# A change to a kernel

A Trainium2 kernel in Tile. Each change is traced through the code before it is run; then its result is given, and at the end why.

## The inputs

The reference program's inputs, by name, type and shape:

~~~text
x: float32 [2708, 512]
adj: float32 [2708, 2708]
L1_gnn_Wks: float32 [8, 512, 64]
L1_gnn_Wqs: float32 [8, 512, 64]
L1_gnn_Wvs: float32 [8, 512, 64]
L1_gnn_Wo: float32 [8, 64, 512]
L2_gnn_W1: float32 [512, 512]
L2_gnn_b1: float32 [512]
L2_gnn_W3: float32 [512, 512]
L2_gnn_b3: float32 [512]
L2_gnn_Wf: float32 [512, 512]
L2_gnn_bf: float32 [512]
L3_gnn_W: float32 [512, 512]
L3_gnn_b: float32 [512]
~~~

## The kernel

This version passes the check below. Parts that the changes do not touch are left out, as marked.

~~~python
from contextlib import ExitStack
from functools import partial
import concourse.bass as bass
import concourse.tile as tile
from concourse import mybir
from concourse.masks import make_identity
from concourse._compat import with_exitstack
FP = mybir.dt.float32
FR = mybir.dt.float32r
BF = mybir.dt.bfloat16
HF = mybir.dt.float16
U32 = mybir.dt.uint32
# ... lines 13 to 17 left out
PSUM = bass.MemoryType.PSUM
DRAM = bass.MemoryType.DRAM
P = 128
LN_EPS = 1e-5
NORM_EPS = 1e-12
MASK_SCALE = 1e16
# ... lines 24 to 27 left out
DENSE = 6
LEAD = 3
HEAD = 3
WHOLE = (6, 6, 6, 6, 6, 6, 4, 4, 4, 4, 4, 4, 3, 3, 3, 4, 4, 4, 3, 3, 3, 0)
CHUNKS = (0, 10, 9, 8, 7, 7, 7, 7, 7, 6, 6, 6, 6, 6, 6, 5, 5, 5, 5, 5, 5, 2)
# ... lines 33 to 52 left out
):
    nc = tc.nc
    N, D = x.shape
    H, _, DK = wk_d.shape
    NT = (N + P - 1) // P
    NFULL = N // P
    TAIL = N - NFULL * P
# ... lines 60 to 62 left out
    UNIT = 4
    assert N % UNIT == 0
    assert all(CHUNKS[m] + NCD <= max(CHUNKS) + 1 for m in range(DENSE, NFULL))
    NCH = 8 * ((max(CHUNKS) + 7) // 8)
    NCA = max(CHUNKS)
    NCL = max(CHUNKS[LEAD:])
    def rows(t):
        return min(P, N - t * P)
    def dense_of(m):
        return WHOLE[m]
    def alone(m):
        return DENSE <= m < NFULL
    const = ctx.enter_context(tc.tile_pool(name="const", bufs=1))
    dram = ctx.enter_context(tc.tile_pool(name="dram", bufs=1, space=DRAM))
    ident = const.tile([P, P], FP, name="ident")
    make_identity(nc, ident)
    ones = const.tile([P, P], FP, name="ones")
    nc.gpsimd.memset(ones, 1.0)
    eps = const.tile([P, 1], FP, name="eps")
    nc.gpsimd.memset(eps, LN_EPS)
    x1 = [dram.tile([P, D], FP, name=f"x1_{t}") for t in range(NT)]
    x2 = [dram.tile([P, D], FP, name=f"x2_{t}") for t in range(NT)]
    hid = dram.tile([N + 1, D], FP, name="hid")
    hidr = dram.tile([N + 1 - HEAD * P, D], FP, name="hidr")
    y = dram.tile([N, D], FP, name="y")
    h0d = dram.tile([N + 1, D], FP, name="h0d")
    g1d = dram.tile([N + 1, D], FP, name="g1d")
    g2d = dram.tile([N + 1, D], FP, name="g2d")
    listed = [dram.tile([P, max(CHUNKS[m], 1), rows(m)], FP, name=f"lst_{m}") for m in range(NT)]
    nonzero = [
        dram.tile([P, dense_of(m) + CHUNKS[m], rows(m)], U8, name=f"nz_{m}") for m in range(NT)
    ]
    GROUP, QUAD = 3, P // 4
    NGROUP = (NT + GROUP - 1) // GROUP
    WIDE, LOW = (N - HEAD * P) // 4, DENSE * P // 2
    assert N % 4 == 0 and BLK < WIDE < BLK + P and LOW + P <= BLK
    def layout(g):
        first = (dense_of(g * GROUP) if g < NT // GROUP else DENSE) * P
# ... lines 101 to 110 stand in the diff
    idx_g = const.tile([P, NT - 1, NCH], U32, name="idx_g")
    def index_g(m):
        return idx_g[:, m - 1, :]
    rdeg = const.tile([P, NT], FP, name="rdeg")
    diag_c, self_w = (const.tile([P, NT], FP, name=name) for name in ("diag_c", "self_w"))
    nc.gpsimd.memset(diag_c, 0.0)
    ones_b = const.tile([P, 1], BF, name="ones_b")
    nc.gpsimd.memset(ones_b, 1.0)
    adj_units = bass.AP(adj_t.tensor, 0, [[UNIT, N * N // UNIT], [1, UNIT]])
# ... lines 120 to 128 left out
    def load_w(pool, src, name, first=None):
        w = pool.tile([P, NCD, D], FP, name=name)
        if first:
            first(w)
        nc.sync.dma_start(out=w, in_=src.rearrange("(c p) k -> p c k", p=P))
        return w
    def norm(pool, xt, n, dst, func=AF.Identity, keep=None):
# ... lines 136 to 140 left out
        nc.scalar.activation(rstd[:n], mv[:n, 1:2], AF.Sqrt, bias=eps[:n])
        nc.vector.reciprocal(rstd[:n], rstd[:n])
        shift = keep[1] if keep else pool.tile([P, 1], FP, name="shift")
        nc.vector.tensor_scalar(
            shift[:n], mv[:n, 0:1], rstd[:n], -1.0, op0=ALU.mult, op1=ALU.mult
        )
        nc.scalar.activation(dst[:n], xt[:n], func, scale=rstd[:n], bias=shift[:n])
    def transpose_relu(psum, hn, n, dst):
        pt = psum.tile([P, NCD, P], FP, name="pt")
        for c in range(NCD):
            nc.tensor.transpose(pt[:, c, :n], hn[:n, c * P : (c + 1) * P], ident[:n, :n])
        nc.scalar.activation(dst, pt[:, :, :n], AF.Relu)
    def split_b(hi, lo, s, v, scale=1.0):
        nc.scalar.activation(hi, v, AF.Copy, scale=UP * scale)
        if scale == 1.0:
            nc.vector.tensor_tensor(lo, v, hi.bitcast(FP), ALU.subtract)
        else:
            nc.vector.scalar_tensor_tensor(
                lo, v, scale, hi.bitcast(FP), op0=ALU.mult, op1=ALU.subtract
            )
        nc.vector.scalar_tensor_tensor(
            s, lo.bitcast(FP), SHIFT, hi.bitcast(FP), op0=ALU.mult, op1=ALU.add
        )
        nc.scalar.activation(lo, lo.bitcast(FP), AF.Copy, scale=-SHIFT)
    def split_w(pool, raw, tag, first=None):
        w = [pool.tile([P, NCD, D], FR, name=f"{tag}{i}") for i in range(3)]
        for c in range(NCD):
            if first:
                first(w[0][:, c, :])
# ... lines 170 to 173 left out
    with tc.tile_pool(name="l0_slab", bufs=2) as slabs, tc.tile_pool(
        name="l0_h", bufs=1
    ) as hp, tc.tile_pool(name="l0_w", bufs=2) as wp, tc.tile_pool(
        name="l0_acc", bufs=2, space=PSUM
    ) as ps_acc, tc.tile_pool(name="l0_small", bufs=1, space=PSUM) as ps_small, tc.tile_pool(
        name="l0_list", bufs=3, space=PSUM
    ) as ps_list, tc.tile_pool(name="l0_tr", bufs=1, space=PSUM) as ps_tr, tc.tile_pool(
        name="l0_y", bufs=1, space=PSUM
    ) as ps_y:
        zero = wp.tile([1, D], FP, name="xt", bufs=3)
        nc.gpsimd.memset(zero, 0.0)
        for gd in (h0d, g1d, g2d, hid):
# ... lines 186 to 191 stand in the diff
            nc.gpsimd.memset(counts[:, i, i : i + 1], 1.0)
        ahead_of = hp.tile([P, P], FP, name="ahead_of")
        nc.vector.memset(ahead_of, 0.0)
        for d in range(QUAD, P, QUAD):
            nc.vector.tensor_add(ahead_of[:, d:], ahead_of[:, d:], ident[:, : P - d])
        off_diag = hp.tile([P, P], BF, name="off_diag")
        nc.vector.tensor_scalar(off_diag, ident, -1.0, 1.0, op0=ALU.mult, op1=ALU.add)
        kept = hp.tile([P, 2, NT], FP, name="kept")
        diag = hp.tile([P, NT], FP, name="diag")
        nc.vector.memset(diag, 0.0)
        place_i = hp.tile([P, NCH], I32, name="place_i")
        nc.gpsimd.iota(place_i, pattern=[[P, NCH]], base=1, channel_multiplier=1)
        places = hp.tile([P, NCH], FP, name="places")
        nc.vector.tensor_copy(places, place_i)
        pending, pending_c = [], []
        def in_slab():
            return slabs.tile([P, N], FP, name="ar", bufs=3).bitcast(HF)
        def count(masks):
            ms = list(masks)
            r, g = len(ms), NGROUP if ms[0] == 0 else ms[0] // GROUP
            first, wide, low = layout(g)
            lows, wides = (ps_list.tile([P, BLK], FP, name="list") for _ in range(2))
            def fill(bank, at, b, c0, w):
                for i, m in enumerate(ms):
                    n = rows(m)
                    nc.tensor.matmul(
                        bank[b * QUAD : (b + 1) * QUAD, at : at + w],
                        counts[:n, m % GROUP, :],
# ... lines 220 to 223 left out
            near_w = min(wide, BLK)
            for b in range(4):
                fill(wides, 0, b, first + b * wide, near_w)
                if wide > BLK:
                    fill(lows, LOW, b, first + b * wide + BLK, wide - BLK)
            for b in range(2):
                fill(lows, 0, b, b * low, low)
            t = hp.tile([P, WIDE], BF, name="counts4")[:, :wide]
            nc.scalar.copy(t[:, :near_w], wides[:, :near_w])
            if wide > BLK:
                nc.scalar.copy(t[:, BLK:], lows[:, LOW : LOW + wide - BLK])
            tl = hp.tile([P, LOW], BF, name="counts2")[: 2 * QUAD, :low]
            nc.scalar.copy(tl, lows[: 2 * QUAD, :low])
            for dst, src in ((cnt_l[g, : 2 * QUAD, :low], tl), (cnt_b[g, :, :wide], t)):
# ... lines 238 to 241 left out
        def degrees():
            total = in_slab()[: (NGROUP + 1) * GROUP, :N].bitcast(BF)
            for g in range(NGROUP + 1):
                load_counts(g, GROUP, total[g * GROUP : (g + 1) * GROUP])
            deg = ps_list.tile([P, NT], FP, name="list")
            for t in range(NT):
                n = rows(t)
                nc.tensor.matmul(
                    deg[:n, t : t + 1],
                    total[:, t * P : t * P + n],
                    ones_b[: (NGROUP + 1) * GROUP],
# ... lines 253 to 255 left out
            has = wp.tile([P, NT], FP, name="has", bufs=1)
            nc.vector.tensor_scalar(has, diag, 0.0, None, op0=ALU.not_equal)
            nc.vector.tensor_tensor(rdeg[:, :NFULL], deg[:, :NFULL], has[:, :NFULL], ALU.add)
            nc.vector.reciprocal(rdeg[:, :NFULL], rdeg[:, :NFULL])
            if TAIL:
                nc.vector.reciprocal(rdeg[:TAIL, NFULL:], deg[:TAIL, NFULL:])
            nc.vector.scalar_tensor_tensor(
                self_w[:, :NFULL],
                diag_c[:, :NFULL],
                0.0,
                rdeg[:, :NFULL],
                op0=ALU.not_equal,
                op1=ALU.mult,
            )
            nc.vector.tensor_scalar_mul(diag_c, diag_c, EPS12)
        def load_counts(g, r, dst):
            behind_w, wide, low = layout(g)
            for num, w, first, src in ((2, low, 0, cnt_l), (4, wide, behind_w, cnt_b)):
                nc.sync.dma_start(
                    out=dst[:, first : first + num * w].rearrange("i (b w) -> i b w", b=num),
                    in_=src[g, : num * QUAD, :w].rearrange("(b i) w -> i b w", b=num)[:r],
# ... lines 277 to 283 stand in the diff
            )
            ahead = ps_list.tile([P, BLK], FP, name="list")
# ... lines 286 to 292 stand in the diff
            r = m % GROUP + 1
            first = dense_of(m) * P
            total = both[QUAD : QUAD + r, :N].bitcast(BF)
            rank = both[:r, :N]
            load_counts(m // GROUP, r, total)
            nc.vector.tensor_scalar_min(rank[:, first:], total[:, first:], 1.0)
# ... lines 299 to 337 stand in the diff
                c = slice(c0, c0 + 8)
                at = wp.tile([P, 8], U32, name="found")
                nc.vector.max_index(at, want[:, c], ranks)
                nc.vector.tensor_scalar(
                    index_g(m)[:, c],
                    at,
                    float(N - first),
                    float(first),
# ... lines 346 to 370 stand in the diff
            for t in ts:
                h0[t] = hp.tile([P, D], FP, name=f"h{t}")
                nc.sync.dma_start(out=h0[t][: rows(t)], in_=x[span(t)])
        def norm_h0(ts):
            for t in ts:
                n = rows(t)
                keep = [kept[:, i, t : t + 1] for i in range(2)]
                norm(wp, h0[t], n, h0[t], AF.Relu, keep)
# ... lines 379 to 387 left out
        def value_weights():
            wvo = hp.tile([P, NCD, D], FP, name="wvo")
            wvt = wset.tile([P, NCD, D], FP, name="wa2")
            for r in range(NCD):
                pt = ps_tr.tile([P, NCD, P], FP, name="pt")
                for c in range(NCD):
                    for k in range(0, P, DK):
                        head = wv[:, (r * P + k) // DK, c, :]
                        nc.tensor.matmul(
                            pt[k : k + DK, c, :], head, ident, start=True, stop=True
# ... lines 398 to 414 left out
        def score_bound(last):
            sq = hp.tile([P, 2], FP, name="sq")
            for i, wqk in enumerate(scores):
                behind(sq[:1, i : i + 1], last)
                nc.scalar.activation(wqk, wqk, AF.Square, accum_out=sq[:, i : i + 1])
            tot = ps_small.tile([P, P], FP, name="rb")
            nc.tensor.matmul(tot[:, :2], ones, sq, start=True, stop=True)
            nc.scalar.copy(sq, tot[:, :2])
            nc.vector.tensor_mul(sq[:, 0:1], sq[:, 0:1], sq[:, 1:2])
            limit = (SCORE_MAX * float(DK) ** 0.5 / D) ** 2
            over = bad[:1, BAD_BOUND : BAD_BOUND + 1]
            nc.vector.tensor_scalar(over, sq[:1, 0:1], limit, None, op0=ALU.is_lt)
            nc.vector.tensor_scalar(over, over, -1.0, 1.0, op0=ALU.mult, op1=ALU.add)
        FIRST = list(range(LEAD, LEAD + GROUP))
        ZERO = list(range(LEAD))
        LATE = FIRST + ZERO
        masks, row, slab = {}, {}, {}
        def load_slab(m):
            n = rows(m)
            if m in slab:
# ... lines 435 to 469 stand in the diff
                picked = wp.tile([P, P], FP, name="dg")
                d = diag[:, m : m + 1]
                nc.vector.scalar_tensor_tensor(
                    picked, ar[:, cols], 1.0, ident, op0=ALU.mult, op1=ALU.mult, accum_out=d
                )
                others = ps_list.tile([P, BLK], FP, name="list")
                nc.tensor.matmul(others[:, :1], sgn[:, cols], ones_b, start=True, stop=True)
                nc.vector.scalar_tensor_tensor(
                    diag_c[:, m : m + 1], others[:, :1], 0.0, d, op0=ALU.is_equal, op1=ALU.mult
                )
            masks[m], row[m] = sgn, (rn, deg, cnt)
        def row_sum(m):
            n = rows(m)
            ar = slab[m]
            rn, deg, cnt = row[m]
            rsum = wp.tile([P, 1], FP, name="rsum")
            nc.scalar.activation(ar[:n], ar[:n], AF.Copy, accum_out=rsum[:n])
            nc.vector.scalar_tensor_tensor(
                deg[:n], cnt[:n], rn[:n], rsum[:n], op0=ALU.mult, op1=ALU.add
            )
            nc.vector.reciprocal(deg[:n], deg[:n])
        def attended(m):
            n = rows(m)
# ... lines 493 to 509 stand in the diff
            for c0 in range(0, num, NCL):
                k = min(NCL, num - c0)
                ac = slabs.tile([P, NCL, P], FP, name="ac", bufs=3)
                for c in range(k):
                    nc.gpsimd.indirect_dma_start(
# ... lines 515 to 520 stand in the diff
                    )
                if m < LEAD:
                    nc.gpsimd.dma_start(out=listed[m][:, c0 : c0 + k], in_=ac[:, :k, :n])
            gathers[m] = ac[:, :k, :n]
        def gather_rows(m):
            gs = []
            for c in range(CHUNKS[m]):
                g = hp.tile([P, D], FP, name=f"h{DENSE + gather_slot[0] % NGG}")
# ... lines 529 to 541 left out
        tiles_r = list(range(DENSE, NFULL))
        in_order = [list(range(t, min(t + PIECE0, NFULL))) for t in range(0, NFULL, PIECE0)]
        dense_last = [tiles_r[i : i + PIECE0] for i in range(0, len(tiles_r), PIECE0)]
        if TAIL:
            in_order.append([NFULL])
            dense_last.append([NFULL])
# ... lines 548 to 551 left out
            at = slabs.tile([P, PIECE0, P], FP, name="at", bufs=3)
            nc.sync.dma_start(
                out=at[:k, : len(ts), :n],
                in_=adj_t[
                    ts[0] * P : ts[0] * P + k * len(ts), m * P : m * P + n
                ].rearrange("(t p) m -> p t m", p=k),
            )
            return at, k
# ... lines 560 to 569 stand in the diff
                    a,
                    0.0,
                    rb[:k, :n].unsqueeze(1).to_broadcast([k, num, n]),
                    op0=ALU.is_gt,
                    op1=ALU.mult,
                )
                nc.vector.tensor_tensor(inc, inc, a, ALU.add)
            pairs = []
            if m >= LEAD:
                ts = tiles_d[: dense_of(m)]
# ... lines 580 to 582 left out
            for ts in pieces:
                at, k = blocks.pop(m) if m in blocks else load_block(m, ts)
                d = (slice(0, k), slice(0, len(ts)), slice(0, n))
                inc = slabs.tile([P, PIECE0, P], FP, name="inc", bufs=3)
                add_head(inc[d], at[d], k, len(ts))
                pairs += [(inc[:k, i, :n], h0[t][:k]) for i, t in enumerate(ts)]
            if alone(m):
                c = diag_c[:, m : m + 1]
                by = wp.tile([P, 3], FP, name="by")
# ... lines 592 to 598 stand in the diff
                ac, gs = gathers.pop(m)
                pending.append(lambda: nc.sync.dma_start(out=listed[m], in_=ac))
                inc = slabs.tile([P, NCL, P], FP, name="incl")[:, : CHUNKS[m], :n]
                add_head(inc, ac, P, CHUNKS[m])
                nc.vector.tensor_tensor(
                    ac[:1, 0, :1], ac[:1, 0, :1], inc[:1, 0, :1], ALU.min
                )
                pairs += [(inc[:, c, :], g) for c, g in enumerate(gs)]
            return pairs
        order_n = ZERO[:1] + FIRST + ZERO[1:] + list(range(LEAD + GROUP, NT))
        normed, near, far = [0], [LEAD], [LEAD]
        listable = set()
        todo = []
        def do_next(num=1):
            for job in todo[:num]:
# ... lines 614 to 618 left out
            del todo[:num]
            if todo and todo[0].func is search and todo[0].args[0] not in ranks_of:
                load_ranks(todo[0].args[0])
        def stats_to(m):
            while normed[0] <= order_n.index(m):
# ... lines 624 to 630 left out
                if t == 0 or t % GROUP == GROUP - 1 or t >= NT - 2:
                    last_block = count(masks)
                    if t not in ZERO:
                        if dense_of(t):
# ... lines 635 to 641 left out
                if t in LATE:
                    slab.pop(t)
# ... lines 644 to 646 left out
        def gathers_to(m):
# ... lines 648 to 650 left out
            while far[0] <= min(m, near[0] - 1):
                gather_rows(far[0])
                far[0] += 1
        def after(m, hn):
# ... lines 655 to 659 left out
            hT = hTs.pop(m)
# ... lines 661 to 702 left out
        for m in range(NT):
# ... lines 704 to 706 left out
            if m + 2 < NT and m + 2 >= LEAD and dense_of(m + 2):
                blocks[m + 2] = load_block(m + 2, tiles_d[: min(dense_of(m + 2), PIECE0)])
# ... lines 709 to 712 left out
            pairs = incs.pop(m)
# ... lines 714 to 724 left out
            if m:
                after(m - 1, hns.pop(m - 1))
            xt = xs.pop(m)
            nc.vector.scalar_tensor_tensor(
                xt[:n], acc[:n], row.pop(m)[1][:n], xt[:n], op0=ALU.mult, op1=ALU.add
# ... lines 730 to 738 left out
            if 0 <= step < len(LATE):
                load_slab(LATE[step])
            if 0 < step <= len(LATE):
                count_signs(LATE[step - 1], xt[:1, :1])
                attended(LATE[step - 1])
# ... lines 744 to 751 left out
                for t in range(1, LEAD):
                    gather_adj(t)
            if m == NT // 2 + 3:
                wr = load_w(wset, w1_d, "wr", lambda w: behind(w[:1, 0, :1], xt[:1, :1]))
            if m == NT // 2 + 5:
                w1 = split_w(
                    wset, wr, "wa", lambda w: behind(w[:1, :1], xt[:1, :1])
# ... lines 759 to 769 stand in the diff
    wp = short.enter_context(tc.tile_pool(name="wp", bufs=2))
    ps_a = short.enter_context(tc.tile_pool(name="ps_a", bufs=2, space=PSUM))
    ps_t = short.enter_context(tc.tile_pool(name="ps_t", bufs=2, space=PSUM))
    ps_p = short.enter_context(tc.tile_pool(name="ps_p", bufs=1, space=PSUM))
    NGG = 8
    NSLOT = NT - 2
    order_m = list(range(NFULL))
    if TAIL:
        order_m.insert(NFULL // 2, NFULL)
    order_2 = order_m[:1] + order_m[HEAD:] + order_m[1:HEAD]
    x3_last = dram.tile([P, D], FP, name="x3_last")
# ... lines 781 to 786 left out
    def sum_banks(dst, main, mixed, n):
        nc.scalar.activation(dst[:n], main[:n], AF.Copy, scale=1.0 - EPS12)
        nc.vector.scalar_tensor_tensor(
            dst[:n], mixed[:n], EPS12, dst[:n], op0=ALU.mult, op1=ALU.add
# ... lines 791 to 798 left out
    def relu_parts(v, n):
        pt = ps_t.tile([P, NCD, P], FP, name="pt")
        for c in range(NCD):
            turn(
                nc.tensor.transpose(pt[:, c, :n], v[:n, c * P : (c + 1) * P], ident[:n, :n])
            )
        hi, lo, s = (
            wp.tile([P, NCD, P], FR, name=f"v_{part}") for part in ("hi", "lo", "s")
        )
        d = (slice(None), slice(None), slice(0, n))
        nc.scalar.activation(hi[d], pt[d], AF.Relu, scale=UP)
        nc.vector.scalar_tensor_tensor(
            lo[d], pt[d], 0.0, hi[d].bitcast(FP), op0=ALU.max, op1=ALU.subtract
        )
        nc.vector.scalar_tensor_tensor(
            s[d], lo[d].bitcast(FP), SHIFT, hi[d].bitcast(FP), op0=ALU.mult, op1=ALU.add
        )
        return hi, lo, s
    def project3(parts, n, w, pool=None, names=("main", "mixed")):
# ... lines 818 to 820 left out
        for acc, a, b, first, last in (
# ... lines 822 to 824 left out
        ):
            for c in range(NCD):
                turn(
                    nc.tensor.matmul(
# ... lines 829 to 831 left out
                        start=first and c == 0,
# ... lines 833 to 838 left out
    others = [list(range(t, min(t + PIECE, NFULL))) for t in range(DENSE, NFULL, PIECE)]
    if TAIL:
        others.append([NFULL])
# ... lines 842 to 851 left out
    def load_listed(m):
        both = ap.tile([P, NCA + 1, P], FP, name="ac")
        ac = both[:, : CHUNKS[m], : rows(m)]
        nc.sync.dma_start(out=ac, in_=listed[m])
        return ac, both[:, -NCD:, :].rearrange("p c k -> p (c k)")
    def gather(m, gd, gs=None):
        gs = gs or [gathered() for _ in range(CHUNKS[m])]
        for c in range(CHUNKS[m]):
# ... lines 860 to 868 left out
    def aggregate(m, parts, shifted, gd, marked, bias):
        n = rows(m)
        whole, num = dense_of(m), CHUNKS[m]
        if marked:
            nz = ap.tile([P, NMARK, P], U8, name="nz", bufs=3)
            def mark(i, a):
                k, ts = a.shape[:2]
                nc.scalar.activation(nz[:k, i : i + ts, :n], a, AF.Sign)
        main = ps_a.tile([P, D], FP, name="agg") if dense_of(m) else None
        mixed = ps_a.tile([P, D], FP, name="aggs")
        chunks = []
        if num:
            ac, spare = load_listed(m)
            if alone(m):
                nc.sync.dma_start(out=spare, in_=gd[span(m)])
                nc.vector.scalar_tensor_tensor(
                    spare, spare, diag_c[:, m : m + 1], bias, op0=ALU.mult, op1=ALU.add
                )
                bias = spare
# ... lines 888 to 890 left out
        for ts in ([t for t in ts if t < whole] for ts in dense):
# ... lines 892 to 902 left out
            nc.vector.tensor_tensor(lo[d], raw, hi[d].bitcast(FP), ALU.subtract)
            nc.vector.scalar_tensor_tensor(
                s[d], lo[d].bitcast(FP), SHIFT, hi[d].bitcast(FP), op0=ALU.mult, op1=ALU.add
            )
            for i, t in enumerate(ts):
                ghi, glo, gs_ = gs[i]
                first, last = t == 0, t == whole - 1
                for acc, a, b, st, sp in (
                    (main, hi, ghi, first, False),
                    (main, lo, glo, False, last),
                    (mixed, s, gs_, first, False),
                ):
                    turn(nc.tensor.matmul(acc[:n], a[:k, i, :n], b[:k], start=st, stop=sp))
        if chunks:
            for c, (a, g) in enumerate(chunks):
                turn(
                    nc.tensor.matmul(
# ... lines 920 to 922 left out
                        start=(c == 0 and not dense_of(m)),
# ... lines 924 to 936 left out
        if marked:
            nc.sync.dma_start(out=nonzero[m], in_=nz[:, : whole + num, :n])
        return main, mixed, bias
    def aggregated(m, parts, shifted, gd, bias, marked=False):
        n = rows(m)
        u = wp.tile([P, D], FP, name="u")
        main, mixed, bias = aggregate(m, parts, shifted, gd, marked, bias)
        if dense_of(m):
            nc.scalar.activation(u[:n], main[:n], AF.Copy, scale=1.0 - EPS12)
            nc.vector.tensor_add(u[:n], u[:n], bias[:n])
            nc.vector.scalar_tensor_tensor(
                u[:n], mixed[:n], EPS12, u[:n], op0=ALU.mult, op1=ALU.add
            )
        else:
            nc.vector.scalar_tensor_tensor(
                u[:n], mixed[:n], EPS12, bias[:n], op0=ALU.mult, op1=ALU.add
# ... lines 953 to 956 left out
    def load_bias(src, name):
        row = wsetb.tile([P, D], FP, name=name)
        nc.sync.dma_start(out=row, in_=src.unsqueeze(0).to_broadcast([P, D]))
        return row
# ... lines 961 to 964 left out
    def fetch(t):
# ... lines 966 to 969 left out
        nc.gpsimd.indirect_dma_start(
# ... lines 971 to 973 left out
            in_offset=bass.IndirectOffsetOnAxis(ap=idx[:n, t : t + 1], axis=0),
        )
    def first_product(t):
# ... lines 977 to 986 left out
        main, mixed = project3(relu_parts(hn, n), n, w1, *banks)
# ... lines 988 to 1009 left out
    for i, m in enumerate(order_m):
        in_turn[0] = i > 0
        if i:
            last = order_m[i - 1]
            near = relu_parts(sums.pop(last), rows(last))
# ... lines 1015 to 1020 left out
    g2_rows(m, relu_parts(sums.pop(m), rows(m)))
# ... lines 1022 to 1036 left out
    def split_h(hi, ht, n):
        nc.scalar.copy(hi[:n], ht[:n])
        lo = ht[:n].bitcast(FR)
        nc.vector.tensor_tensor(lo, ht[:n], hi[:n].bitcast(FP), ALU.subtract)
# ... lines 1041 to 1069 left out
        return wp.tile([P, NCD, P], FR, name=name).rearrange("p c k -> p (c k)")
    FULL = (0, 1, 2, 3)
    listed_h, marks, banks = {}, {}, {}
    def gather_h(m):
        whole, num = dense_of(m), CHUNKS[m]
        nz = marks[m] = ap.tile([P, NMARK, P], U8, name="nz", bufs=3)
        nc.sync.dma_start(out=nz[:, : whole + num, : rows(m)], in_=nonzero[m])
        listed_h[m] = gather(
            m, hidr if whole else hid, [next(places_h) for _ in range(num)]
# ... lines 1079 to 1090 left out
    def products_of(m):
        return 2 * (dense_of(m) + CHUNKS[m])
    def whole_h(m, pieces=dense):
        n = rows(m)
        for ts in ([t for t in ts if t < dense_of(m)] for ts in pieces):
# ... lines 1096 to 1104 left out
    def listed_products(m):
        n = rows(m)
        whole, num = dense_of(m), CHUNKS[m]
        mask = ap.tile([P, NCA + 1, P], FR, name="ac")[:, :num, :n]
        nc.scalar.copy(mask, marks[m][:, whole : whole + num, :n])
        for c, g in enumerate(listed_h.pop(m)):
# ... lines 1111 to 1115 left out
    def finish_h(m):
        n = rows(m)
        if m == NFULL:
            xo = wp.tile([P, D], FP, name="go")
            nc.sync.dma_start(out=xo[:n], in_=x3_last[:n])
        else:
            xo = x3.pop(m)
        nc.vector.scalar_tensor_tensor(
            xo[:n], banks.pop(m)[:n], rdeg[:n, m : m + 1], xo[:n], op0=ALU.mult, op1=ALU.add
# ... lines 1125 to 1134 left out
    def full_steps():
# ... lines 1136 to 1141 left out
        for ts in dense + others:
# ... lines 1143 to 1151 left out
            for j, m in enumerate(FULL):
# ... lines 1153 to 1155 left out
                nc.vector.tensor_scalar(mask, raw, 0.0, None, op0=ALU.not_equal)
# ... lines 1157 to 1163 left out
    order_3 = [m for m in range(NT) if m not in FULL and m != NFULL]
    order_3.insert(NT // 2, NFULL)
    FIRST = 2
    EARLY, FINAL = [list(range(HEAD, DENSE)), list(range(HEAD - 1))], [[HEAD - 1]]
    assert order_2[-1] == HEAD - 1
    zs = {}
    def x3_rows(m, parts):
# ... lines 1171 to 1177 left out
        if m == NFULL:
            xt = wp.tile([P, D], FP, name="go")
        else:
            place = {order_2[-1]: "gs0", NSLOT: f"slot{order_2[-1]}"}.get(m, f"slot{m}")
# ... lines 1182 to 1184 left out
        if m == NFULL:
            nc.sync.dma_start(out=x3_last[:n], in_=xt[:n])
        norm(wp, xt, n, z)
        zs[m] = z
    def hid_rows(m, parts):
        n = rows(m)
        main, mixed = project3(parts, n, w)
        go = wp.tile([P, D], FP, name="go")
        sum_banks(go, main, mixed, n)
        nc.vector.tensor_add(go[:n], go[:n], bl[:n])
        nc.sync.dma_start(out=hid[span(m)], in_=go[:n])
        if m >= HEAD:
            r0 = (m - HEAD) * P
            nc.sync.dma_start(out=hidr[r0 : r0 + n], in_=go[:n])
        elif m == order_2[-1]:
            hi, lo = (gp.tile([P, D], FR, name=f"g{part}{m}") for part in ("hi", "lo"))
            nc.scalar.copy(hi, go)
            nc.vector.tensor_tensor(lo, go, hi.bitcast(FP), ALU.subtract)
            halves[m] = hi, lo
        if alone(m):
# ... lines 1205 to 1214 stand in the diff
            if m == 0:
                w = split_w(wsetb, wr, "wb")
            if dense_of(m) and m not in FULL:
# ... lines 1218 to 1232 stand in the diff
    for k in order_3[:AHEAD]:
        if k not in marks:
            gather_h(k)
        whole_h(k, EARLY)
    for i, m in enumerate(order_3):
        listed_products(m)
        if i < AHEAD:
# ... lines 1240 to 1249 left out
        if i == 1:
            some = wp.tile([P, 1], FP, name="some", bufs=1)
            nc.vector.tensor_reduce(some, bad, AX.X, ALU.add)
            tot = ps_t.tile([P, 1], FP, name="pt")
            nc.tensor.matmul(tot, ones, some, start=True, stop=True)
# ... lines 1255 to 1260 left out
    x3 = [dram.tile([P, D], FP, name=f"x3_{t}") for t in range(NT)]
    with tc.If(general > 0):
        with tc.tile_pool(name="l0_g", bufs=2) as gp, tc.tile_pool(
            name="l0_gh", bufs=1
        ) as hp, tc.tile_pool(name="l0_gps", bufs=2, space=PSUM) as ps:
            hs = []
            for t in range(NT):
# ... lines 1268 to 1270 left out
                h = hp.tile([P, D], FP, name=f"h{t}")
                norm(gp, xt, n, h, AF.Relu)
                hs.append(h)
            for m in range(NT):
                n = rows(m)
                cols = slice(m * P, m * P + n)
                ar = gp.tile([P, N], FP, name="ar")
                nc.sync.dma_start(out=ar[:n], in_=adj[cols])
                pos = gp.tile([P, N], FP, name="pos", bufs=1)
                nc.vector.tensor_scalar(pos[:n], ar[:n], 0.0, None, op0=ALU.is_gt)
                rsum, cnt, rn = (
                    gp.tile([P, 1], FP, name=name) for name in ("rsum", "cnt", "rn")
                )
                nc.vector.tensor_reduce(cnt[:n], pos[:n], AX.X, ALU.add)
                nc.vector.tensor_reduce(rsum[:n], ar[:n], AX.X, ALU.add)
                nc.scalar.activation(rn[:n], cnt[:n], AF.Sqrt)
                nc.vector.tensor_scalar_max(rn[:n], rn[:n], NORM_EPS)
                nc.vector.reciprocal(rn[:n], rn[:n])
                dg = gp.tile([P, P], FP, name="dg")
                nc.vector.tensor_scalar(dg[:n, :n], ident[:n, :n], rn[:n], None, op0=ALU.mult)
                rb = ps.tile([P, P], FP, name="rb")
                nc.tensor.matmul(rb[:, :n], ones[:n], dg[:n, :n], start=True, stop=True)
                nc.vector.scalar_tensor_tensor(
                    cnt[:n], cnt[:n], rn[:n], rsum[:n], op0=ALU.mult, op1=ALU.add
                )
                nc.vector.reciprocal(cnt[:n], cnt[:n])
                acc = ps.tile([P, D], FP, name="acc")
                for t in range(NT):
# ... lines 1299 to 1302 left out
                    nc.vector.scalar_tensor_tensor(
                        inc[:k, :n], at[:k, :n], 0.0, rb[:k, :n], op0=ALU.is_gt, op1=ALU.mult
# ... lines 1305 to 1311 left out
                nc.vector.scalar_tensor_tensor(
                    xt[:n], acc[:n], cnt[:n], xt[:n], op0=ALU.mult, op1=ALU.add
                )
                nc.sync.dma_start(out=x1[m][:n], in_=xt[:n])
        with tc.tile_pool(name="l1_qkv", bufs=1) as qkvp:
# ... lines 1317 to 1320 left out
            qk_scale = float(DK) ** -0.5
            with tc.tile_pool(name="l1_pw", bufs=1) as pwp, tc.tile_pool(
                name="l1_ph", bufs=2
            ) as php, tc.tile_pool(name="l1_px", bufs=3) as pxp, tc.tile_pool(
                name="l1_pps", bufs=2, space=PSUM
            ) as ps_tr, tc.tile_pool(name="l1_pacc", bufs=4, space=PSUM) as ps_acc:
# ... lines 1327 to 1368 left out
            with tc.tile_pool(name="l1_bias", bufs=2) as bp, tc.tile_pool(
                name="l1_p", bufs=2
            ) as pp, tc.tile_pool(name="l1_pT", bufs=3) as ptp, tc.tile_pool(
                name="l1_x", bufs=1
            ) as xp, tc.tile_pool(name="l1_st", bufs=4) as stp, tc.tile_pool(
                name="l1_s", bufs=2, space=PSUM
            ) as ps_s, tc.tile_pool(name="l1_t", bufs=2, space=PSUM) as ps_t, tc.tile_pool(
                name="l1_o", bufs=1, space=PSUM
            ) as ps_o, tc.tile_pool(name="l1_y", bufs=1, space=PSUM) as ps_y:
                SW = 2 * BLK
                for m in range(NT):
                    n = rows(m)
                    cols = slice(m * P, m * P + n)
                    bias = bp.tile([P, N], FP, name="bias")
                    nc.sync.dma_start(out=bias[:n], in_=adj[cols])
                    nc.vector.tensor_max(bias[:n, cols], bias[:n, cols], ident[:n, :n])
                    nc.vector.tensor_scalar(
                        bias[:n], bias[:n], 1.0, MASK_SCALE, op0=ALU.subtract, op1=ALU.mult
# ... lines 1387 to 1389 left out
                    for h in range(H):
                        oc, r0 = divmod(h * DK, P)
                        p = pp.tile([P, N], FP, name="p")
                        for s0 in range(0, N, SW):
# ... lines 1394 to 1404 left out
                            nc.vector.tensor_add(
                                p[:n, s0 : s0 + sw], s[:n, :sw], bias[:n, s0 : s0 + sw]
# ... lines 1407 to 1410 left out
                        nc.scalar.activation(
                            p[:n], p[:n], AF.Exp, bias=nmax[:n], accum_out=sums[:n, h : h + 1]
                        )
                        for t0 in range(0, NT, 4):
# ... lines 1415 to 1417 left out
                            for t in ts:
                                k = rows(t)
                                nc.tensor.transpose(
                                    pt[:k, t - t0, :n], p[:n, t * P : t * P + k], ident[:n, :n]
# ... lines 1422 to 1426 left out
                            if len(full) < len(ts):
                                copy(pT[:TAIL, len(full), :n], pt[:TAIL, len(full), :n])
# ... lines 1429 to 1440 left out
                    nc.vector.tensor_tensor(
                        o[:n].rearrange("p (h k) -> p h k", k=DK),
                        acc_o[:n].rearrange("p (h k) -> p h k", k=DK),
                        rs[:n].unsqueeze(2).to_broadcast([n, H, DK]),
                        ALU.mult,
                    )
                    po = ps_y.tile([P, NCD, P], FP, name="y")
                    for c in range(NCD):
                        nc.tensor.transpose(
                            po[:, c, :n], o[:n, c * P : (c + 1) * P], ident[:n, :n]
# ... lines 1451 to 1458 left out
        with ExitStack() as gen:
            atp = gen.enter_context(tc.tile_pool(name="at", bufs=2))
            wp = gen.enter_context(tc.tile_pool(name="wp", bufs=3))
            hp = gen.enter_context(tc.tile_pool(name="hp", bufs=2))
# ... lines 1463 to 1466 left out
            gp = l2.enter_context(tc.tile_pool(name="g", bufs=2))
# ... lines 1468 to 1476 left out
            nc.sync.dma_start(out=bf, in_=bf_d.unsqueeze(0).to_broadcast([P, D]))
            nc.sync.dma_start(out=bl, in_=b_d.unsqueeze(0).to_broadcast([P, D]))
# ... lines 1479 to 1481 left out
            groups = [list(range(t, min(t + GRP, NFULL))) for t in range(0, NFULL, GRP)]
            if TAIL:
                groups.append([NFULL])
            def adj_blocks(c0, nb):
                for g in groups:
                    a = atp.tile([P, GRP, BLK], FP, name="a")
                    if rows(g[0]) < P:
                        nc.sync.dma_start(
                            out=a[:TAIL, 0, :nb], in_=adj_t[NFULL * P : N, c0 : c0 + nb]
# ... lines 1491 to 1502 left out
            def norm_project(xt, n, wmat, dst, bias=None):
                hn = wp.tile([P, D], FP, name="hn")
                norm(wp, xt, n, hn)
                hT = hp.tile([P, NCD, P], FP, name="hTt")
# ... lines 1507 to 1509 left out
                if bias is None:
                    nc.vector.tensor_copy(dst, acc[:n])
                else:
                    nc.vector.tensor_add(dst, acc[:n], bias[:n])
            def aggregate_relu(g, bias, c0, nb, block, count):
                accs = [ps_a.tile([P, BLK], FP, name=f"agg{c}") for c in range(NCD)]
                for t, k, a in adj_blocks(c0, nb):
                    if count:
                        nz = wp.tile([P, BLK], FP, name="nz", bufs=2)
                        nc.vector.tensor_scalar(
# ... lines 1520 to 1523 left out
                            op0=ALU.not_equal,
                            op1=ALU.add,
                            accum_out=degp[:k, t, block : block + 1],
# ... lines 1527 to 1535 left out
                hT = hp.tile([P, NCD, BLK], FP, name="hT")
                for c in range(NCD):
                    nc.scalar.activation(
                        hT[:, c, :nb], accs[c][:, :nb], AF.Relu, bias=bias[:, c : c + 1]
# ... lines 1540 to 1589 left out
            for t in range(NT):
# ... lines 1591 to 1594 left out
                nc.vector.tensor_tensor(
                    lo[:n, t, :], ht[:n], hi[:n, t, :].bitcast(FP), ALU.subtract
# ... lines 1597 to 1600 left out
            for block in range(NB):
# ... lines 1602 to 1609 left out
                for t, k, a in adj_blocks(c0, nb):
                    nz = wp.tile([P, BLK], FR, name="mask", bufs=2)
                    nc.vector.tensor_scalar(nz[:k, :nb], a[:k, :nb], 0.0, None, op0=ALU.not_equal)
# ... lines 1613 to 1622 left out
                for m in nodes:
                    n = rows(m)
                    xo = wp.tile([P, D], FP, name="xo", bufs=4)
                    nc.vector.scalar_tensor_tensor(
                        xo[:n], accs[m][:n], rdeg[:n, m : m + 1], xs[m][:n], op0=ALU.mult, op1=ALU.add
# ... lines 1628 to 1656 left out
~~~

## The check

Each version is built for the chip and then run in the instruction-level simulator with its race detector on. The run must end, and the outputs must be finite and agree with the reference within bounds. A version can fail by a data race, a semaphore race, a deadlock, NaN or inf, wrong values, a read of memory that it has not written, or a refusal by the build. The simulator fills memory that was never written with NaN and refuses most reads of bytes that still belong to an earlier tile. Tile gives a tile its slot at its first write; tiles of one tag take their slots in the order in which the code first writes them, while other ready work may be reordered; a deadlock over slots is found when the kernel is built. The race detector takes semaphore waits and drains, with what follows from them, as order. Queue order serves between TensorE's matmuls and transposes, except in the row-tile case below; on another engine it does not order a compute instruction's write after an earlier compute instruction's read, whatever the distance. It also counts as data races, when nothing orders them, two engines on one PSUM bank and 32-partition quadrant, reads included; two matmuls from different row tiles of one tiling mode into one bank and quadrant; and two Pool instructions in which different Q7 cores both read or both write the same 16 partitions, the cores being counted from each operand's start partition. A wait on an engine's compute instruction covers its earlier compute instructions. Most reads of SBUF or PSUM bytes last written under another tensor's name are refused, padding included.

## Change 1, to the kernel above

~~~diff
--- before.py
+++ after.py
@@ -101,10 +101,10 @@
         return first, (N - first) // 4, first // 2
     cnt_b = dram.tile([NGROUP + 1, P, WIDE], BF, name="cnt_b")
     cnt_l = dram.tile([NGROUP + 1, P, LOW], BF, name="cnt_l")
-    rank_b = dram.tile([NGROUP, P, WIDE], HF, name="rank_b")
-    rank_l = dram.tile([1, N], HF, name="rank_l")
+    rank_b = dram.tile([NGROUP, GROUP, 4 * WIDE + 1], HF, name="rank_b")
+    rank_l = dram.tile([1, N + 1], HF, name="rank_l")
     idx = const.tile([P, NT], U32, name="idx")
-    BAD_BOUND, BAD_NEG, BAD_MANY = NT, NT + 1, 2 * NT + 1
+    BAD_NEG, BAD_MANY, BAD_BOUND = NT, 2 * NT, 3 * NT
     bad = const.tile([P, 3 * NT + 1], FP, name="bad")
     nc.gpsimd.memset(bad, 0.0)
     flag = const.tile([P, 1], I32, name="flag")
@@ -186,6 +186,30 @@
             nc.gpsimd.dma_start(out=gd[N:], in_=zero)
         nc.gpsimd.dma_start(out=hidr[N - HEAD * P :], in_=zero)
         idx_a = hp.tile([P, NT, NCH], U32, name="idx_a")
+        tops = hp.tile([P, NT, 8], FP, name="tops")
+        at_top = hp.tile([P, NT, 8], U32, name="at_top")
+        cnts, sums_sgn, ends, caps = (
+            hp.tile([P, NT], FP, name=name) for name in ("cnts", "sums_sgn", "ends", "caps")
+        )
+        tiny = hp.tile([P, 1], FP, name="tiny")
+        for t, v in ((cnts, 0.0), (sums_sgn, 0.0), (ends, 0.0), (tiny, NORM_EPS * NORM_EPS)):
+            nc.gpsimd.memset(t, v)
+        for t in range(NT):
+            nc.gpsimd.memset(caps[:, t : t + 1], float(CHUNKS[t] * P + 1))
+        if TAIL:
+            nc.gpsimd.memset(tops[:, NFULL, :], 0.0)
+            nc.gpsimd.memset(tops[:, NFULL, 0:1], 2.0)
+            nc.gpsimd.memset(at_top[:, NFULL, :], 0)
+        def flags():
+            score = wp.tile([P, NT, 2], FP, name="score", bufs=1)
+            nc.vector.tensor_scalar(
+                score, tops[:, :, 0:2], 1.0, MASK_SCALE, op0=ALU.subtract, op1=ALU.mult
+            )
+            nc.vector.tensor_tensor(bad[:, :NT], score[:, :, 1], score[:, :, 0], ALU.is_ge)
+            nc.vector.tensor_tensor(
+                bad[:, BAD_NEG : BAD_NEG + NT], sums_sgn, cnts, ALU.not_equal
+            )
+            nc.vector.tensor_tensor(bad[:, BAD_MANY : BAD_MANY + NT], ends, caps, ALU.is_gt)
         counts = hp.tile([P, GROUP, QUAD], BF, name="counts")
         nc.gpsimd.memset(counts, 0.0)
         for i in range(GROUP):
@@ -277,7 +301,8 @@
                 )
         def rank_blocks(ms, last_block):
             wide = layout(ms[0] // GROUP)[1]
-            rk = hp.tile([P, WIDE], HF, name="rk")[:, :wide]
+            row_end = hp.tile([P, WIDE + 1], HF, name="rk")
+            rk, end = row_end[:, :wide], row_end[:, wide : wide + 1]
             sums, offs = (wp.tile([P, 1], FP, name=name) for name in ("sums", "offs"))
             nc.vector.tensor_scalar(
                 rk, last_block, 1.0, None, op0=ALU.min, op1=ALU.add, accum_out=sums
@@ -286,7 +311,13 @@
             nc.tensor.matmul(ahead[:, :1], ahead_of, sums, start=True, stop=True)
             nc.scalar.copy(offs, ahead[:, :1])
             nc.vector.tensor_tensor_scan(rk, rk, rk, offs[:, 0:1], ALU.add, ALU.max)
-            nc.sync.dma_start(out=rank_b[ms[0] // GROUP, :, :wide], in_=rk)
+            nc.vector.tensor_scalar_add(end, row_end[:, wide - 1 : wide], 1.0)
+            for b in range(4):
+                w = wide + b // 3
+                nc.sync.dma_start(
+                    out=rank_b[ms[0] // GROUP, : len(ms), b * wide : b * wide + w],
+                    in_=row_end[b * QUAD : b * QUAD + len(ms), :w],
+                )
         def rank_rows(ms):
             both = in_slab()
             m = ms[-1]
@@ -299,39 +330,30 @@
             nc.vector.tensor_tensor_scan(
                 rank[:, first:], rank[:, first:], rank[:, first:], 0.0, ALU.add, ALU.max
             )
-            if first:
-                nc.sync.dma_start(
-                    out=rank_b[m // GROUP, :, : (N - first) // 4].rearrange(
-                        "(b i) w -> i b w", b=4
-                    )[:r],
-                    in_=rank[:, first:].rearrange("i (b w) -> i b w", b=4),
-                )
-            else:
-                nc.sync.dma_start(out=rank_l, in_=rank)
+            nc.vector.tensor_scalar_add(both[:r, N : N + 1], rank[:, N - 1 : N], 1.0)
+            nc.sync.dma_start(
+                out=rank_b[m // GROUP, :r, : N - first + 1] if first else rank_l,
+                in_=both[:r, first : N + 1],
+            )
         ranks_of = {}
         def load_ranks(m):
             first = dense_of(m) * P
             num = N - first
             if first:
                 ranks = slabs.tile([P, N + 1 - HEAD * P], HF, name="ranks", bufs=2)
-                ranks = ranks[:, : num + 1]
-                q, wide = m % GROUP, num // 4
-                row = rank_b[m // GROUP, :, :wide].rearrange("(b i) w -> i b w", b=4)[q : q + 1]
-                nc.sync.dma_start(
-                    out=ranks[:, :num].rearrange("p (b w) -> p b w", b=4),
-                    in_=row.to_broadcast([P, 4, wide]),
-                )
+                q = m % GROUP
+                row = rank_b[m // GROUP, q : q + 1, : num + 1]
             else:
-                ranks = in_slab()[:, : N + 1]
-                nc.sync.dma_start(out=ranks[:, :N], in_=rank_l.to_broadcast([P, N]))
+                ranks, row = in_slab(), rank_l
+            ranks = ranks[:, : num + 1]
+            nc.sync.dma_start(out=ranks, in_=row.to_broadcast([P, num + 1]))
             ranks_of[m] = ranks
         def search(m):
             first = dense_of(m) * P
             num = N - first
             ranks = ranks_of.pop(m)
-            end = wp.tile([P, 1], FP, name="end")
-            nc.vector.tensor_scalar_add(end, ranks[:, num - 1 : num], 1.0)
-            nc.vector.tensor_copy(ranks[:, num : num + 1], end)
+            end = ends[:, m : m + 1]
+            nc.vector.tensor_copy(end, ranks[:, num : num + 1])
             want = wp.tile([P, NCH], FP, name="want")
             nc.vector.tensor_scalar(want, places, end, None, op0=ALU.min)
             for c0 in range(0, CHUNKS[m], 8):
@@ -346,25 +368,14 @@
                     op0=ALU.min,
                     op1=ALU.add,
                 )
-                node = wp.tile([P, 8], FP, name="node")
                 nc.vector.tensor_scalar(
-                    node,
+                    idx_a[:, m, c],
                     at,
                     float(N - 1 - first),
                     float(N // UNIT),
                     op0=ALU.min,
                     op1=ALU.mult,
                 )
-                nc.vector.tensor_scalar_add(
-                    idx_a[:, m, c], node, float((first * N + m * P) // UNIT)
-                )
-            nc.vector.tensor_scalar(
-                bad[:, BAD_MANY + m : BAD_MANY + m + 1],
-                end,
-                float(CHUNKS[m] * P + 1),
-                None,
-                op0=ALU.is_gt,
-            )
         NGG = NT - DENSE
         h0 = {}
         def load_h0(ts):
@@ -435,35 +446,26 @@
                 return
             slab[m] = slabs.tile([P, N], FP, name="ar", bufs=3)
             nc.sync.dma_start(out=slab[m][:n], in_=adj[m * P : m * P + n])
-        def flag_negative(m, sum_sgn, cnt):
-            n = rows(m)
-            nc.vector.tensor_tensor(
-                bad[:n, BAD_NEG + m : BAD_NEG + m + 1], sum_sgn[:n], cnt[:n], ALU.not_equal
-            )
         def count_signs(m, last):
             sgn = slabs.tile([P, N], BF, name="sgn", bufs=GROUP)
-            cnt, sum_sgn = (wp.tile([P, 1], FP, name=name, bufs=4) for name in ("cnt", "sum_sgn"))
             behind(sgn[:1, :1], last)
-            nc.scalar.activation(sgn, slab[m], AF.Sign, accum_out=sum_sgn)
-            nc.scalar.activation(sgn, sgn, AF.Relu, accum_out=cnt)
-            flag_negative(m, sum_sgn, cnt)
+            nc.scalar.activation(sgn, slab[m], AF.Sign, accum_out=sums_sgn[:, m : m + 1])
+            nc.scalar.activation(sgn, sgn, AF.Relu, accum_out=cnts[:, m : m + 1])
         def row_norm(m):
             n = rows(m)
             ar = slab[m]
-            cnt, sum_sgn = (wp.tile([P, 1], FP, name=name, bufs=4) for name in ("cnt", "sum_sgn"))
+            cnt, sum_sgn = cnts[:, m : m + 1], sums_sgn[:, m : m + 1]
+            if m in LATE:
+                cnt = sum_sgn = wp.tile([P, 1], FP, name="sum_sgn", bufs=4)
             rn, deg = (wp.tile([P, 1], FP, name=name, bufs=10) for name in ("rn", "deg"))
             sgn = slabs.tile([P, N], BF, name="sgn", bufs=GROUP)
             nc.scalar.activation(sgn[:n], ar[:n], AF.Sign, accum_out=sum_sgn[:n])
             if m in LATE:
-                cnt = sum_sgn
                 nc.vector.tensor_scalar_max(cnt[:n], cnt[:n], 0.0)
             else:
                 nc.scalar.activation(sgn[:n], sgn[:n], AF.Relu, accum_out=cnt[:n])
-            nc.scalar.activation(rn[:n], cnt[:n], AF.Sqrt)
-            nc.vector.tensor_scalar_max(rn[:n], rn[:n], NORM_EPS)
+            nc.scalar.activation(rn[:n], cnt[:n], AF.Sqrt, bias=tiny[:n])
             nc.vector.reciprocal(rn[:n], rn[:n])
-            if m not in LATE:
-                flag_negative(m, sum_sgn, cnt)
             if alone(m):
                 cols = slice(m * P, (m + 1) * P)
                 nc.vector.tensor_tensor(sgn[:, cols], sgn[:, cols], off_diag, ALU.mult)
@@ -493,17 +495,8 @@
             cols = slice(m * P, m * P + n)
             ar = slab.pop(m)
             nc.vector.tensor_max(ar[:n, cols], ar[:n, cols], ident[:n, :n])
-            top = wp.tile([P, 8], FP, name="top")
-            nc.vector.max(top[:n], ar[:n])
-            at_top = wp.tile([P, 8], U32, name="at_top")
-            nc.vector.max_index(at_top[:n], top[:n], ar[:n])
-            nc.vector.tensor_copy(idx[:n, m : m + 1], at_top[:n, 0:1])
-            nc.vector.tensor_scalar(
-                top[:n, 0:2], top[:n, 0:2], 1.0, MASK_SCALE, op0=ALU.subtract, op1=ALU.mult
-            )
-            nc.vector.tensor_tensor(
-                bad[:n, m : m + 1], top[:n, 1:2], top[:n, 0:1], ALU.is_ge
-            )
+            nc.vector.max(tops[:n, m, :], ar[:n])
+            nc.vector.max_index(at_top[:n, m, :], tops[:n, m, :], ar[:n])
         gathers, gather_slot = {}, [0]
         def gather_adj(m):
             n, num = rows(m), CHUNKS[m]
@@ -515,6 +508,7 @@
                         out=ac[:, c, :n],
                         out_offset=None,
                         in_=adj_units,
+                        element_offset=dense_of(m) * P * N + m * P,
                         in_offset=bass.IndirectOffsetOnAxis(
                             ap=idx_a[:, m, c0 + c : c0 + c + 1], axis=0
                         ),
@@ -560,10 +554,10 @@
         def incidence(m):
             n = rows(m)
             rn = row[m][0]
-            dg = wp.tile([P, P], FP, name="dg")
-            nc.vector.tensor_scalar(dg[:n, :n], ident[:n, :n], rn[:n], None, op0=ALU.mult)
             rb = ps_small.tile([P, P], FP, name="rb")
-            nc.tensor.matmul(rb[:, :n], ones[:n], dg[:n, :n], start=True, stop=True)
+            nc.tensor.matmul(
+                rb[:, :n], rn[:n].to_broadcast([n, P]), ident[:n, :n], start=True, stop=True
+            )
             def add_head(inc, a, k, num):
                 nc.vector.scalar_tensor_tensor(
                     inc,
@@ -592,7 +586,7 @@
                 nc.scalar.activation(by[:, 2:3], c, AF.Sign)
                 nc.scalar.activation(by[:, 2:3], by[:, 2:3], AF.Identity, scale=rn, bias=c)
                 nc.scalar.activation(by[:, :2], kept[:, :, m], AF.Copy, scale=by[:, 2:3])
-                own = wp.tile([P, D], FP, name="own")
+                own = wp.tile([P, D], FP, name="own", bufs=1)
                 nc.scalar.activation(own, xs[m], AF.Relu, scale=by[:, 0:1], bias=by[:, 1:2])
                 pairs.append((ident, own))
             if m >= LEAD:
@@ -759,11 +753,13 @@
                 )
                 wr = load_w(wset, w3_d, "wr")
         flush()
+        nc.vector.tensor_copy(idx, at_top[:, :, 0])
         degrees()
         after(NT - 2, None)
         after(NT - 1, hns.pop(NT - 1))
         after(NT - 1, None)
         flush()
+        flags()
     gp = short.enter_context(tc.tile_pool(name="g", bufs=1))
     wsetb = short.enter_context(tc.tile_pool(name="wsetb", bufs=1))
     ap = short.enter_context(tc.tile_pool(name="ap", bufs=2))
@@ -1205,10 +1201,12 @@
             nc.vector.scalar_tensor_tensor(
                 x3[m], go, self_w[:, m : m + 1], x3[m], op0=ALU.mult, op1=ALU.add
             )
-    for i in range(NT + 2):
+    for i in range(NT + 3):
         if 1 <= i <= NT:
             last = order_2[i - 1]
             near = relu_parts(sums.pop(last), rows(last))
+        if i >= 3:
+            far = relu_parts(zs.pop(order_2[i - 3]), rows(order_2[i - 3]))
         if i < NT:
             m = order_2[i]
             sums[m] = aggregated(m, second_parts, second_product, g2d, bias3)
@@ -1218,15 +1216,13 @@
                 nc.vector.tensor_scalar_add(
                     index_g(m)[:, : CHUNKS[m]], index_g(m)[:, : CHUNKS[m]], float(-HEAD * P)
                 )
-        elif i == NT:
+        elif i == NT + 1:
             for k in order_3[:FIRST]:
                 gather_h(k)
-        if i >= 2:
-            far = relu_parts(zs.pop(order_2[i - 2]), rows(order_2[i - 2]))
         if 1 <= i <= NT:
             x3_rows(last, near)
-        if i >= 2:
-            hid_rows(order_2[i - 2], far)
+        if i >= 3:
+            hid_rows(order_2[i - 3], far)
     in_turn[0] = False
     steps = full_steps()
     AHEAD = 3
~~~

### Trace

1. Hunks in order.
 - DRAM shapes: `rank_b` becomes `[NGROUP, GROUP, 4 * WIDE + 1]` and `rank_l` becomes `[1, N + 1]`. The `BAD_*` columns are renumbered.
 - New `hp` tiles `tops`, `at_top`, `cnts`, `sums_sgn`, `ends`, `caps`, `tiny`, and a new `flags()`.
 - `rank_blocks` stores its end value in column `wide` of `rk` and issues four DMAs.
 - `rank_rows` writes column N and issues one DMA. `load_ranks` reads one row, and `search` copies the end.
 - `idx_a` loses its constant offset, which moves to `element_offset` in `gather_adj`.
 - Sign counts go to columns. The square root takes bias `tiny`. `attended` writes `tops` and `at_top`.
 - `incidence` builds `rb` from a broadcast `rn`. `own` goes to `bufs=1`.
 - `idx` is copied once, and `flags()` runs after the last flush.
 - The second-layer loop runs NT + 3 trips, `far` lags by 3, and the early `gather_h` moves to `i == NT + 1`.

2. Numbers. `WHOLE` has 22 entries and its last is 0, so NT = 22. N = 2708 fits every assertion. Then NFULL = 21, TAIL = 20, NGROUP = 8, WIDE = (2708 − 384)/4 = 581, LOW = 384, and `rank_b` rows hold 2325 values.

3. Are all rank columns written? For group 1 (m = 3, 4, 5), first = 768 and wide = 485. Trips b = 0, 1, 2 write 485 columns at 0, 485 and 970. Trip b = 3 writes 485 + 1 at 1455, so columns 0..1940 are filled. `load_ranks` reads `num + 1` = 1941. For group 4 or 6, first = 384 and wide = 581, so the fill is 2325, exactly the row and exactly the `ranks` tile `N + 1 - HEAD * P`.

4. Are all rank rows written? Only `len(ms)` rows are stored, starting at row 0, while the reader takes `m % GROUP`. A list such as [1, 2] would leave row 2 unwritten. `order_n` runs 0, 3, 4, 5, 1, 2, 6..., and `count` fires at t = 0, 5, 2, 8, ... The list [1, 2] does occur in `count`, but the branch printed after it is `if t not in ZERO`. `rank_rows` uses `r = m % GROUP + 1`, which is 3 for m = 2 and covers rows 0..2. Its `if first` branch exists for a dense group. Groups [3,4,5] to [18,19,20] have length 3 and start at a multiple of 3. The calling lines are left out; the printed ones show no short list reaching `rank_blocks`.

5. `rank_rows` end. `both` is an FP slab of N columns viewed as HF, hence 2N columns, so column N exists. `total` lies on partitions 32 and up, so it is untouched. For m = 21, r = 1 and first = 0, so the DMA is [1, N + 1] on both sides. For m = 2 it is [3, 1941] on both sides.

6. Is the fp16 end exact? The old code also rounded it into `ranks`. Integers to 2048 are exact and the largest cap is 10·128 + 1 = 1281, so the comparison `ends > caps` is unaffected. `ends` for an unsearched tile stays 0, below its cap of at least 1. `want` takes `end` as a [P, 1] FP pointer, which is a legal DVE scalar.

7. Gather addresses. The old unit index was node·(N/4) + (first·N + m·P)/4, scaled by 4. The new index is node·677 scaled by 4, plus first·N + m·P elements. Both give (node + first)·N + m·P. The greatest node is N − 1 − first, so the run ends at row N − 1, column m·P + n ≤ N: in bounds. The product is at most 2707·677, about 1.83 million, exact below 2^24 as the Trainium skill on VectorE requires for integers computed in FP32. How the builder scales `element_offset` is not printed; its name gives elements.

8. Who writes `tops` before `flags` reads it? Full tiles are written on 128 partitions by `max`. The tail column is preset on all partitions and rows 0..19 are overwritten. Preset rows give scores 1e16 and −1e16, so `is_ge` is 0. `at_top` is preset likewise, so the whole-tile copy into `idx` meets written bytes. `cnts` and `sums_sgn` are zeroed, so rows past the tail compare equal. LATE tiles fill theirs in `count_signs`, and their `row_norm` uses a scratch tile as before. The two Pool memsets on `tops` both start at partition 0, so the same cores write the same partitions.

9. `bad`: the groups are 0..21, 22..43 and 44..65, with the bound at 66, in 67 columns. No overlap. `score_bound` uses the renumbered constant, and the final reduction takes all columns.

10. `rn`. The bias is 1e-24, a normal FP32 value whose root is 1e-12, the old floor. For counts of 1 and up it vanishes in rounding. Reciprocal stays finite at 1e12.

11. `rb`. The stationary operand [n, 128] is `rn` with step 0, and the moving operand is `ident[:n, :n]`. Element (p, j) is the sum over k of rn[k]·ident[k, j], which is rn[j]. The old product gave the same. Zeros times 1e12 are zero. Dim 0 still steps one row, so the partition rule in the Trainium skill on SBUF is kept. Only the bank of `rb` is written, as before.

12. Can `own` with one slot deadlock? The second `own` write waits for the matmul of the previous pair list. That matmul reads `ident` and the earlier `own`, both written ahead of the next incidence in the code. It needs nothing from the blocked write, so ScalarE waits and PE proceeds. The lines of the accumulation are left out; no printed cycle.

13. Space. `tops` and `at_top` add 704 B each and the four columns 352 B, plus `tiny` and `score`. One `own` copy (D·4 B) and several small tiles go away. The total cannot be formed; growth is a few hundred bytes or negative.

14. The lag of 3. In trip i, `far` reads z(i−3), then `x3_rows` writes z(i−1), with z(i−2) alive: two live tiles, matching `wp` at `bufs=2` if the unprinted z uses the default. The `v_*` sets are near and far, two per trip as before. The last trip, i = 24, handles `order_2[21]`, so all 22 are projected.

15. Does `gather_h` see finished rows? `order_2` is 0, then 19 tiles, then 1, 2. The last `hidr` writer is index 19. Its `hid_rows` runs at i = 22, before the gather at i = 23. Tiles 4 and 5 are dense and their gathers read `hidr`, so tiles 1 and 2, written later, are not needed by the gather. Tile records the DRAM order in either case.

16. Weighing. No printed fault stands. The riskiest new access is the read of `rank_b` row q with its end column; `w = wide + b // 3` and three-row groups close it. Residual doubt lies in `element_offset`, the left-out caller of `rank_blocks` and the space total. The forecast is a pass.

Verdict before the run: it passes the check (chance of passing: 80 in 100).

### Result

The version passed the check. It also gave the right result on a Trainium2 chip.

## Why change 1 passed

A near version produced NaN or inf:

~~~text
NonfiniteError: hidr_114 has 22016 nan elements, 33.59375% of the runs that the gather moves
~~~

From that version to this one:

~~~diff
--- before.py
+++ after.py
@@ -1217,5 +1217,5 @@
                     index_g(m)[:, : CHUNKS[m]], index_g(m)[:, : CHUNKS[m]], float(-HEAD * P)
                 )
-        elif i == NT:
+        elif i == NT + 1:
             for k in order_3[:FIRST]:
                 gather_h(k)
~~~

The easiest place to break is the first `gather_h`, because the change makes `hid_rows` lag by three trips instead of two. `order_2` holds tile 0, then 19 entries, then 1 and 2. Its last entry with `m >= HEAD` is at index 19, and that entry makes the last write of `hidr` rows.

Before the change, those rows came at i = 21 and the gather at i = 22. Now `hid_rows(order_2[i - 3], far)` writes them at i = 22. In each trip the gather branch stands above that call. With N = 2708, NT = 22, so the near version's `elif i == NT:` traced the gather in trip 22, ahead of the write. `elif i == NT + 1:` puts it in trip 23, after it.

The first two tiles of `order_3` are 4 and 5. Both are dense, so `hidr if whole else hid` picks `hidr`, and their gathers need nothing from tiles 1 and 2, whose rows are written at i = 23 and 24.

The near run reports `hidr_114` with 22016 NaN elements, 33.59375% of the runs the gather moves. That share is 43/128 of 65536 elements. At that point index 19's tile is the only part of `hidr` still unwritten: indices 1 to 18 were written by trip 21, and the last row was zeroed at the start. Only the condition on the gather differs between the two versions. The rule comes from the check: the simulator fills memory that was never written with NaN. Tile orders conflicting accesses as the code issues them, so it cannot make an earlier gather wait for a later write.

The trace in hindsight. Step 15 decided it: index 19 is written at i = 22, and the gather follows at i = 23. Its closing words, "Tile records the DRAM order in either case", protect nothing if the gather is issued first, as the near run shows; the trip numbers carry the step. Step 16 ranked `rank_b` as riskiest, though the near failure was at `hidr`.

Step 4 rested on the left-out caller of `rank_blocks`, step 12 on the left-out accumulation, step 14 on the unprinted allocation of `z`, and step 7 on the name `element_offset`. The pass settles these, and the space total of step 13, for this version; the chip run also gave the right result.

To carry over. When a software-pipelined loop gains one trip of lag, recompute the trip and in-trip position of the last write that each gather needs, and check that the gather is issued after it.
